# A change to a kernel

A Trainium2 kernel in Tile for eight cores. Each change is traced through the code before it is run; then its result is given, and at the end why.

## The inputs

From the reference program:

~~~python
kernel_name = 'mk_vit_tower_d1_tok_img768_r4_5b4ac8'
~~~

The reference program's inputs, by name, type and shape, before any split over the cores:

~~~text
x: bfloat16 [64, 3, 224, 224]
L0_tok_W_lin: bfloat16 [192, 768]
L0_tok_b_lin: bfloat16 [192]
L0_tok_cls_token: bfloat16 [1, 192]
L0_attn_Wq: bfloat16 [192, 192]
L0_attn_bq: bfloat16 [192]
L0_attn_Wk: bfloat16 [192, 192]
L0_attn_bk: bfloat16 [192]
L0_attn_Wv: bfloat16 [192, 192]
L0_attn_bv: bfloat16 [192]
L0_ffn_posembed: bfloat16 [16, 192]
L0_ffn_pos_w: bfloat16 [192, 192]
L0_ffn_pos_b: bfloat16 [192]
L0_ffn_gate_w: bfloat16 [192, 192]
L0_ffn_gate_b: bfloat16 [192]
L0_ffn_eg_w: bfloat16 [16, 96, 192]
L0_ffn_eu_w: bfloat16 [16, 96, 192]
L0_ffn_ed_w: bfloat16 [16, 192, 192]
L0_ffn_sg_w: bfloat16 [192, 384]
L0_ffn_su_w: bfloat16 [192, 384]
L0_ffn_sd_w: bfloat16 [384, 192]
L0_ffn_ln_g: bfloat16 [192]
L0_ffn_ln_b: bfloat16 [192]
L0_ffn_m1_w: bfloat16 [192, 192]
L0_ffn_m1_b: bfloat16 [192]
L0_ffn_m2_w: bfloat16 [192, 192]
L0_ffn_m2_b: bfloat16 [192]
~~~

## The kernel

This version passes the check below.

~~~python
import math
import concourse.bass as bass
import concourse.tile as tile
from concourse import mybir
from concourse.masks import make_identity
F32 = mybir.dt.float32
BF = mybir.dt.bfloat16
I32 = mybir.dt.int32
I16 = mybir.dt.int16
ALU = mybir.AluOpType
ACT = mybir.ActivationFunctionType
D = 192
C = 96
NIMG = 8
TOK = 197
T = NIMG * TOK
NT = T // 128
REM = T - NT * 128
E = 16
NLB = E * REM // 128
L0 = REM
PB = 11
HMAX = 13.9
HSTEP = HMAX / (1 << (PB - 1))
KMID = float(1 << 19)
KHALF = 519000.0
MAGIC = 12582912.0
PSLACK = 1200.0
KBUFS = 5
LANES = 3
XBUFS = 1
ATH = 1500.0
TTH = 2500.0
PTH = 1500.0
def input_shard_spec():
    return {"x": (("core_a", "core_b", "hbm"), None, None, None)}
def _stages(n, keep):
    st = []
    p = 1
    while p < n:
        k = p
        while k >= 1:
            prs = []
            for x in range(n):
                if k == p:
                    ok = (x // k) % 2 == 0
                else:
                    q = x % (2 * p)
                    ok = (q // k) % 2 == 1 and q + k < 2 * p
                if ok and x + k < n:
                    prs.append(x)
            moves = []
            prs = [x for x in prs if x // (2 * p) * 2 * p + p < n]
            if 2 * p > n:
                if k == p // 2:
                    moves = [x for x in prs if x >= keep]
                    prs = [x for x in prs if x < keep]
                elif k == p:
                    prs = [x for x in prs if x < n - p]
                else:
                    prs = [x for x in prs if x + k < n - (p - keep)]
            if prs:
                st.append((k, prs, moves))
            k //= 2
        p *= 2
    live = set(range(keep))
    res = []
    for k, prs, moves in reversed(st):
        both, mx, mn = [], [], []
        after = set(live)
        moves = [x for x in moves if x in live]
        live -= set(moves)
        mvsrc = {x + k for x in moves}
        for x in prs:
            a, b = x in live, (x + k) in live
            if a and b:
                both.append(x)
            elif a:
                mx.append(x)
            elif b:
                mn.append(x)
        for x in both + mx + mn:
            live.add(x)
            live.add(x + k)
        live |= mvsrc
        wrote = set(both) | set(mx) | {x + k for x in both + mn} | set(moves)
        res.append((k, both, mx, mn, sorted(after - wrote), moves))
    return res[::-1]
def _groups(xs):
    xs = sorted(xs)
    runs = []
    for x in xs:
        if runs and runs[-1][0] + runs[-1][1] == x:
            runs[-1][1] += 1
        else:
            runs.append([x, 1])
    def fold(items):
        out = []
        i = 0
        while i < len(items):
            x0, key = items[i]
            n, step = 1, 0
            j = i + 1
            while j < len(items) and items[j][1] == key:
                d = items[j][0] - items[j - 1][0]
                if n == 1:
                    step = d
                elif d != step:
                    break
                n += 1
                j += 1
            out.append((x0, (n, step if n > 1 else 0, key)))
            i = j
        return out
    l1 = fold([(x, r) for x, r in runs])
    l2 = fold(l1)
    res = []
    for x0, (no, so, (nm, sm, r)) in l2:
        res.append((x0, no, so, nm, sm, r))
    return res
STAGES = _stages(D, C)
def _split(both, share):
    n = len(both)
    want = int(n * share + 0.5)
    if want == 0:
        return n
    best = None
    for g in range(max(1, want * 3 // 4), min(n, want * 5 // 4 + 1) + 1):
        cost = len(_groups(both[:n - g])) * 69 + len(_groups(both[n - g:])) * 140 + abs(g - want) * 16
        if best is None or cost < best[0]:
            best = (cost, n - g)
    return best[1]
def _wires(t, g, b, shift=0):
    x0, no, so, nm, sm, r = g
    ap = [list(t.ap[0])]
    if no > 1:
        ap.append([so * b, no])
    if nm > 1:
        ap.append([sm * b, nm])
    ap.append([1, r * b])
    return bass.AP(t.tensor, t.offset + (x0 + shift) * b, ap)
def _plan(share):
    res = []
    for k, both, mx, mn, cp, mv in STAGES:
        nd = _split(both, share) if share > 0 else len(both)
        res.append((k, _groups(both + mx), _groups(both[:nd] + mn), _groups(both[nd:]), _groups(cp), _groups(mv)))
    return res
SHARES = (0.0, 0.15, 0.3, 0.45)
PLANS = {s: _plan(s) for s in SHARES}
def _gsize(gs):
    return sum(g[1] * g[3] * g[5] for g in gs)
def _cost(pl, b):
    k, gmx, gmn, ggp, gcp, gmv = pl
    dve = sum(70 + 1.04 * b * _gsize([g]) for g in gmx + gmn)
    pool = sum(250 + 4.48 * b * _gsize([g]) for g in ggp)
    return dve, pool
class _Meter:
    def __init__(self, eng, key, load):
        self._eng, self._key, self._load = eng, key, load
        self._fs = None
    def __getattr__(self, name):
        fn = getattr(self._eng, name)
        def call(*a, **k):
            o = k["out"] if "out" in k else a[0]
            n = 1
            for s in o.shape[1:]:
                n *= s
            if self._key == "T":
                lhs = a[1]
                c = 30 + n / 1.4 * (4 if lhs.dtype == F32 else 1)
            elif self._key == "P":
                c = 110 + n * (2.24 if name == "tensor_tensor" else 1.07)
            elif self._key == "A":
                c = 70 + 0.83 * n + (300 if "accum_out" in k else 0)
                fs = a[2] if len(a) > 2 else None
                if fs in (ACT.Exp, ACT.Silu) and fs != self._fs:
                    self._fs = fs
                    c += 1300
            else:
                c = 70 + 1.04 * n
            self._load[self._key] += c
            return fn(*a, **k)
        return call
NST = len(STAGES)
def kernel(tc, ins, outs):
    nc = tc.nc
    out = outs[0]
    busy = {"D": 0.0, "A": 0.0, "T": 0.0, "P": 0.0}
    V, A, P, PE_ = (_Meter(e, k, busy) for e, k in ((nc.vector, "D"), (nc.scalar, "A"), (nc.gpsimd, "P"), (nc.tensor, "T")))
    QA = nc.scalar
    from contextlib import ExitStack
    with ExitStack() as es:
        cp = es.enter_context(tc.sbuf_pool(name="const", bufs=1))
        wk = es.enter_context(tc.sbuf_pool(name="work", bufs=2))
        pp = es.enter_context(tc.psum_pool(name="ps", bufs=1))
        def ps(tag, shape, dt=F32, bufs=1):
            return pp.tile(shape, dt, name=tag, tag=tag, bufs=bufs)
        lp = es.enter_context(tc.sbuf_pool(name="left", bufs=1))
        pre_es = ExitStack()
        pre = pre_es.enter_context(tc.sbuf_pool(name="pre", bufs=1))
        ident = cp.tile([128, 128], BF, name="ident")
        make_identity(nc, ident[:])
        def warm(n):
            wps = ps("w", [128, 4, 128], F32, 2)
            for i in range(n):
                PE_.matmul(wps[:, i % 4, :], ident[:], ident[:], start=True, stop=True)
        warm(16)
        identf = cp.tile([128, 128], F32, name="identf")
        V.tensor_copy(out=identf[:], in_=ident[:])
        def load(name, shape, src, eng=None, dt=BF, pool=None):
            t = (pool or cp).tile(shape, dt, name=name)
            (eng or nc.sync).dma_start(out=t[:], in_=src)
            return t
        x = ins["x"]
        isq = 1.0 / math.sqrt(D)
        Xs = {}
        def loadx(n):
            X = wk.tile([C, 16 + 14 * 224], BF, name="X", bufs=XBUFS)
            Xs[n] = X
            P.memset(X[:, 0:16], 0.0)
            for c in range(3):
                src = x[n, c, :, :].rearrange("(pi si) w -> si pi w", si=16)
                nc.sync.dma_start(out=X[c * 16:c * 16 + 16, 16:].rearrange("p (a w) -> p a w", w=224), in_=src)
                nc.sync.dma_start(
                    out=X[48 + c * 16:64 + c * 16, 16:].rearrange("p (a w) -> p a w", w=224)[:, :, 0:216],
                    in_=src[:, :, 8:224],
                )
        kc = "(c p) f -> p c f"
        wl_nat = load("wl_nat", [C, 2, 768], ins["L0_tok_W_lin"].rearrange(kc, p=C), pool=pre)
        bc = cp.tile([33, D], BF, name="bc")
        V.memset(bc[:], 0.0)
        QA.dma_start(out=bc[0:1, :], in_=ins["L0_tok_b_lin"].rearrange("(o f) -> o f", o=1))
        QA.dma_start(out=bc[32:33, :], in_=ins["L0_tok_cls_token"][:, :])
        aux = cp.tile([33, 99], BF, name="aux")
        V.memset(aux[:], 0.0)
        V.memset(aux[0:1, 1:99], 1.0)
        V.memset(aux[32:33, 0:1], 1.0)
        wkvT = cp.tile([C + 1, 2, 2 * D], F32, name="wkvT")
        bkv = pre.tile([C + 1, 2 * D], BF, name="bkv")
        QA.dma_start(out=bkv[C:C + 1, 0:D], in_=ins["L0_attn_bk"].rearrange("(o f) -> o f", o=1))
        QA.dma_start(out=bkv[C:C + 1, D:2 * D], in_=ins["L0_attn_bv"].rearrange("(o f) -> o f", o=1))
        V.tensor_copy(out=wkvT[C:C + 1, 1, :], in_=bkv[C:C + 1, :])
        wkn = load("wkn", [C, 2, D], ins["L0_attn_Wk"].rearrange(kc, p=C), QA, pool=pre)
        wvn = load("wvn", [C, 2, D], ins["L0_attn_Wv"].rearrange(kc, p=C), QA, pool=pre)
        wq1b = pre.tile([C, 2, D + 1], BF, name="wq1b")
        QA.dma_start(out=wq1b[:, :, 0:D], in_=ins["L0_attn_Wq"].rearrange(kc, p=C))
        with nc.allow_non_contiguous_dma(reason="bias column"):
            QA.dma_start(out=wq1b[:, :, D:D + 1], in_=ins["L0_attn_bq"].rearrange("(c p o) -> p c o", p=C, o=1))
        loadx(0)
        wq1 = cp.tile([C, 2, D + 1], F32, name="wq1")
        P.tensor_copy(out=wq1[:], in_=wq1b[:])
        wT = cp.tile([C, 8, D], BF, name="wT")
        for c in range(2):
            p = ps("pa", [C, 8, C], BF, 3)
            v = wl_nat[:, c, :].rearrange("p (cs h s) -> p s h cs", h=2, s=8)
            wl_r = pre.tile([C, 8, 2, 48], BF, name="wl_r", bufs=2)
            for h in range(2):
                V.tensor_copy(out=wl_r[:, :, h, :], in_=v[:, :, h, :])
            for s in range(8):
                PE_.transpose(p[:, s, :], wl_r[:, s, :, :].rearrange("p h c -> p (h c)"), ident[0:C, 0:C])
            V.tensor_copy(out=wT[:, :, c * C:(c + 1) * C], in_=p[:])
        for wi, wn in enumerate((wkn, wvn)):
            p = ps("pa", [C, 2, D], BF, 3)
            for dc in range(2):
                for ec in range(2):
                    PE_.transpose(p[:, dc, ec * C:(ec + 1) * C], wn[:, ec, dc * C:(dc + 1) * C], ident[0:C, 0:C])
            V.tensor_copy(out=wkvT[0:C, :, wi * D:(wi + 1) * D], in_=p[:])
        warm(32)
        nhalf = cp.tile([128, 1], F32, name="nhalf")
        V.memset(nhalf[:], -0.5)
        first_aggr, last_aggr, last_patch = [None], [None], [None]
        def ln_multi(srcs, eps):
            res = []
            for src, m in srcs:
                st = wk.tile([128, 6], F32, name="st", bufs=4)
                mv = wk.tile([128, 2], F32, name="mv", bufs=4)
                rs = wk.tile([128, 1], F32, name="rs", bufs=4)
                nb = wk.tile([128, 1], F32, name="nb", bufs=4)
                V.bn_stats(st[0:m, :], src)
                last_aggr[0] = V.bn_aggr(mv[0:m, :], st[0:m, :])
                if first_aggr[0] is None:
                    first_aggr[0] = 0
                elif first_aggr[0] == 0:
                    first_aggr[0] = last_aggr[0]
                res.append((m, mv, rs, nb))
            yield
            for m, mv, rs, nb in res:
                P.tensor_scalar(out=rs[0:m, :], in0=mv[0:m, 1:2], scalar1=eps, scalar2=None, op0=ALU.add)
                P.tensor_tensor(out=rs[0:m, :], in0=rs[0:m, :], in1=nhalf[0:m, :], op=ALU.pow)
                P.tensor_scalar(out=nb[0:m, :], in0=mv[0:m, 0:1], scalar1=rs[0:m, :], scalar2=-1.0, op0=ALU.mult, op1=ALU.mult)
            yield
            return [(rs, nb) for m, mv, rs, nb in res]
        hnTs, codes, h2s, hbs, hls, K0s, KFs = {}, {}, {}, {}, {}, {}, {}
        code0 = []
        last_dma = [None]
        def PARTS(t):
            return [(0, NLB)] if t < 0 else [(0, E)]
        def rows_of(t):
            return REM if t < 0 else 128
        def pieces(g0, m):
            res = []
            a = g0
            while a < g0 + m:
                if a < L0:
                    t, c, e = -1, a, L0
                else:
                    t = (a - L0) // 128
                    c, e = (a - L0) % 128, L0 + (t + 1) * 128
                e = min(e, g0 + m)
                res.append((t, c, a - g0, e - a))
                a = e
            return res
        def slot(t):
            if t not in hnTs:
                nr = rows_of(t)
                sfx = "L" if t < 0 else ""
                nb = 1 if t < 0 else 4
                hnTs[t] = wk.tile([C + 1, 2, nr], F32, name="hnT" + sfx, bufs=nb)
                P.memset(hnTs[t][C:C + 1, 1, :], 1.0)
                if t >= 0:
                    codes[t] = wk.tile([nr, D], I32, name="code", bufs=nb)
                h2s[t] = wk.tile([nr, D], F32, name="h2t" + sfx, bufs=1 if t < 0 else 7)
        def image(n):
            if n not in Xs:
                loadx(n)
                yield
            X = Xs[n]
            xnT = wk.tile([C + 1, 2, TOK], F32, name="xnT", bufs=1)
            P.memset(xnT[C:C + 1, 1, :], 1.0)
            hps = [ps("h", [99, D], F32, 2) for _ in range(2)]
            kvs = []
            for k in range(2):
                m = 99 - k
                t0 = 99 * k
                hp = hps[k]
                PE_.matmul(hp[0:m, :], aux[:, k:99], bc[:], start=True, stop=False)
                for s in range(8):
                    o = s + 16 * t0
                    last_patch[0] = PE_.matmul(hp[0:m, :], X[:, o:o + 16 * (m - 1) + 1:16], wT[:, s, :], start=False, stop=(s == 7))
                yield
            if n == 0:
                img0.append(last_patch[0])
            yield
            if n + 1 < NIMG and XBUFS > 1:
                loadx(n + 1)
            MT = ((99, 0), (98, 99))
            lns = yield from ln_multi([(hps[k][0:m, :], m) for k, (m, t0) in enumerate(MT)], 1e-5)
            xns = []
            for k, (m, t0) in enumerate(MT):
                xn = wk.tile([99, D], F32, name="xn", tag="xhn", bufs=2)
                rs, nb = lns[k]
                A.activation(xn[0:m, :], hps[k][0:m, :], ACT.Identity, bias=nb[0:m, :], scale=rs[0:m, :])
                xns.append(xn)
            yield
            tps = []
            for k, (m, t0) in enumerate(MT):
                tp = ps("pa", [C, 2, 100], F32, 3)
                for c in range(2):
                    PE_.transpose(tp[:, c, 0:m], xns[k][0:m, c * C:(c + 1) * C], identf[0:m, 0:m])
                tps.append(tp)
            yield
            for k, (m, t0) in enumerate(MT):
                A.copy(xnT[0:C, :, t0:t0 + m], tps[k][:, :, 0:m])
            yield
            kps = []
            for k, (m, t0) in enumerate(MT):
                kp = ps("pa", [99, 2 * D], F32, 3)
                PE_.matmul(kp[0:m, :], xnT[0:C, 0, t0:t0 + m], wkvT[0:C, 0, :], start=True, stop=False)
                PE_.matmul(kp[0:m, :], xnT[0:C + 1, 1, t0:t0 + m], wkvT[:, 1, :], start=False, stop=True)
                kps.append(kp)
                yield
            for k, (m, t0) in enumerate(MT):
                kv = wk.tile([99, 2 * D], F32, name="kv", bufs=2)
                A.copy(kv[0:m, :], kps[k][0:m, :])
                kvs.append(kv)
            yield
            KV = ps("pa", [C, 2, D], F32, 3)
            for ec in range(2):
                for k in range(2):
                    m = 99 - k
                    PE_.matmul(KV[:, ec, :], kvs[k][0:m, ec * C:(ec + 1) * C], kvs[k][0:m, D:2 * D], start=(k == 0), stop=(k == 1))
            yield
            KVs = wk.tile([C, 2, D], F32, name="KVs", bufs=1)
            A.activation(KVs[:], KV[:], ACT.Copy, scale=isq)
            yield
            Mp = ps("pa", [C + 1, 2, D], F32, 3)
            for dc in range(2):
                for ec in range(2):
                    PE_.matmul(Mp[0:C + dc, dc, :], wq1[:, ec, dc * C:dc * C + C + dc], KVs[:, ec, :], start=(ec == 0), stop=(ec == 1))
            yield
            M = wk.tile([C + 1, 2, D], F32, name="M", bufs=1)
            A.copy(M[0:C, 0, :], Mp[0:C, 0, :])
            A.copy(M[:, 1, :], Mp[:, 1, :])
            yield
            for k in range(2):
                m = 99 - k
                t0 = 99 * k
                hp = hps[k]
                PE_.matmul(hp[0:m, :], xnT[0:C, 0, t0:t0 + m], M[0:C, 0, :], start=False, stop=False, skip_group_check=True)
                PE_.matmul(hp[0:m, :], xnT[:, 1, t0:t0 + m], M[:, 1, :], start=False, stop=True, skip_group_check=True)
                yield
            lns = yield from ln_multi([(hps[k][0:m, :], m) for k, (m, t0) in enumerate(MT)], 1e-5)
            hns, h2l, cds, tps = [], [], [], []
            for k, (m, t0) in enumerate(MT):
                for t, c, o, l in pieces(n * TOK + t0, m):
                    slot(t)
                rs, nb = lns[k]
                hn = wk.tile([99, D], F32, name="hn", tag="xhn", bufs=2)
                A.activation(hn[0:m, :], hps[k][0:m, :], ACT.Identity, bias=nb[0:m, :], scale=rs[0:m, :])
                h2 = wk.tile([99, D], F32, name="h2", bufs=2)
                A.copy(h2[0:m, :], hps[k][0:m, :])
                hns.append(hn)
                h2l.append(h2)
            yield
            for k, (m, t0) in enumerate(MT):
                cd = wk.tile([99, D], I32, name="cd", bufs=2)
                A.activation(cd[0:m, :], hns[k][0:m, :], ACT.Copy, scale=1.0 / HSTEP, bias=float(1 << (PB - 1)))
                tp = ps("pa", [C, 2, 100], F32, 3)
                for c in range(2):
                    PE_.transpose(tp[:, c, 0:m], hns[k][0:m, c * C:(c + 1) * C], identf[0:m, 0:m])
                cds.append(cd)
                if n == 0 and k == 0:
                    code0.append(cd)
                tps.append(tp)
            yield
            for k, (m, t0) in enumerate(MT):
                for t, c, o, l in pieces(n * TOK + t0, m):
                    A.copy(hnTs[t][0:C, :, c:c + l], tps[k][:, :, o:o + l])
                    if t >= 0:
                        nc.sync.dma_start(out=codes[t][c:c + l, :], in_=cds[k][o:o + l, :])
                    last_dma[0] = nc.sync.dma_start(out=h2s[t][c:c + l, :], in_=h2l[k][o:o + l, :])
            yield
        def drain(g):
            for _ in g:
                pass
        done_img = [1]
        img0 = []
        drain(image(0))
        patch0 = img0[0]
        with tc.issue_after(patch0.ins):
            posb = pre.tile([1, D], BF, name="posb")
            QA.dma_start(out=posb[:], in_=ins["L0_ffn_pos_b"].rearrange("(o f) -> o f", o=1))
            pemb = load("pemb", [E, D], ins["L0_ffn_posembed"][:, :], QA, pool=pre)
            posw = load("posw", [C, 2, D], ins["L0_ffn_pos_w"].rearrange(kc, p=C), QA, pool=pre)
            gatew = pre.tile([C + 1, 2, D], BF, name="gatew")
            QA.dma_start(out=gatew[0:C, :, :], in_=ins["L0_ffn_gate_w"].rearrange(kc, p=C))
            QA.dma_start(out=gatew[C:C + 1, 1, :], in_=ins["L0_ffn_gate_b"].rearrange("(o f) -> o f", o=1))
            ones1 = cp.tile([1, 128], BF, name="ones1")
            V.memset(ones1[:], 1.0)
            p = ps("w", [C, 2, E], BF, 2)
            for c in range(2):
                PE_.transpose(p[:, c, :], pemb[:, c * C:(c + 1) * C], ident[0:E, 0:E])
            pembT = pre.tile([C, 2, E], BF, name="pembT")
            V.tensor_copy(out=pembT[:], in_=p[:])
            pl = ps("w", [E, D], F32, 2)
            for c in range(2):
                PE_.matmul(pl[:], pembT[:, c, :], posw[:, c, :], start=(c == 0), stop=False)
            PE_.matmul(pl[:], ones1[0:1, 0:E], posb[:], start=False, stop=True)
            pmx = pre.tile([E, 1], F32, name="pmx")
            V.reduce_max(pmx[:], pl[:], axis=mybir.AxisListType.X)
            V.tensor_scalar(out=pmx[:], in0=pmx[:], scalar1=-1.0, scalar2=None, op0=ALU.mult)
            pe = pre.tile([E, D], F32, name="pe")
            psm = pre.tile([E, 1], F32, name="psm")
            A.activation(pe[:], pl[:], ACT.Exp, bias=pmx[:], accum_out=psm[:])
            V.reciprocal(psm[:], psm[:])
            V.tensor_scalar(out=pe[:], in0=pe[:], scalar1=psm[:], scalar2=None, op0=ALU.mult)
            pt = ps("w", [C, 2, E], F32, 2)
            for c in range(2):
                PE_.transpose(pt[:, c, :], pe[:, c * C:(c + 1) * C], identf[0:E, 0:E])
            peT = cp.tile([C + 1, 2, E], F32, name="peT")
            V.memset(peT[C:C + 1, :, :], 1.0)
            V.tensor_copy(out=peT[0:C, :, :], in_=pt[:])
            gbr = pre.tile([1, D], BF, name="gbr")
            QA.dma_start(out=gbr[:], in_=ins["L0_ffn_gate_b"].rearrange("(o f) -> o f", o=1))
            gm = pre.tile([C, 1], F32, name="gm")
            V.tensor_reduce(gm[:], gatew[0:C, :, :].rearrange("p c f -> p (c f)"), axis=mybir.AxisListType.X, op=ALU.max, apply_absolute_value=True)
            gmT = ps("w", [1, C], F32, 2)
            PE_.transpose(gmT[:], gm[:], identf[0:C, 0:C])
            g1 = pre.tile([1, 2], F32, name="g1")
            V.tensor_reduce(g1[:, 0:1], gmT[:], axis=mybir.AxisListType.X, op=ALU.max)
            V.tensor_reduce(g1[:, 1:2], gbr[:], axis=mybir.AxisListType.X, op=ALU.max, apply_absolute_value=True)
            V.scalar_tensor_tensor(out=g1[:, 0:1], in0=g1[:, 0:1], scalar=HMAX, in1=g1[:, 1:2], op0=ALU.mult, op1=ALU.add)
            V.tensor_scalar(out=g1[:, 0:1], in0=g1[:, 0:1], scalar1=1.0 / KHALF, scalar2=1e-20, op0=ALU.mult, op1=ALU.max)
            onesf = pre.tile([1, 128], F32, name="onesf")
            V.memset(onesf[:], 1.0)
            gpb = ps("w", [128, 1], F32, 2)
            PE_.matmul(gpb[:], onesf[:], g1[:, 0:1], start=True, stop=True)
            isc = cp.tile([128, 1], F32, name="isc")
            V.tensor_scalar(out=isc[:], in0=gpb[:], scalar1=1.0 / (1 << PB), scalar2=None, op0=ALU.mult)
            ks = pre.tile([128, 1], F32, name="ks")
            V.reciprocal(ks[:], gpb[:])
            V.tensor_scalar(out=peT[:], in0=peT[:], scalar1=ks[0:C + 1, :], scalar2=None, op0=ALU.mult)
            magic = cp.tile([1, 2 * D], BF, name="magic")
            V.memset(magic[:], MAGIC + KMID)
            rep = pre.tile([REM, E, REM], BF, name="rep")
            V.tensor_copy(out=rep[:], in_=ident[0:REM, 0:REM].unsqueeze(1).broadcast_to([REM, E, REM]))
        gwh = cp.tile([C + 1, 2, E, D], BF, name="gwh")
        gwl = cp.tile([C + 1, 2, E, D], BF, name="gwl")
        def gate_weights():
            for e in range(0, E, 4):
                for c in range(2):
                    q = C + c
                    f = pre.tile([C + 1, 4, D], F32, name="gwf", bufs=8)
                    V.tensor_tensor(
                        out=f[0:q],
                        in0=gatew[0:q, c, :].unsqueeze(1).broadcast_to([q, 4, D]),
                        in1=peT[0:q, c, e:e + 4].unsqueeze(2).broadcast_to([q, 4, D]),
                        op=ALU.mult,
                    )
                    A.copy(gwh[0:q, c, e:e + 4, :], f[0:q])
                    eng = P if c else V
                    eng.tensor_tensor(out=gwl[0:q, c, e:e + 4, :], in0=f[0:q], in1=gwh[0:q, c, e:e + 4, :], op=ALU.subtract)
        def kgen_left():
            hnT = hnTs[-1]
            hb = wk.tile([C + 1, 2, 128], BF, name="hb", bufs=6)
            P.tensor_copy(out=hb[0:C, :, 0:REM], in_=hnT[0:C, :, :])
            hbs[-1] = hb
            K = lp.tile([128, D, NLB], I32, name="KL", bufs=3)
            K0s[(-1, 0)] = K
            lT = pre.tile([C + 1, 2, E, REM], F32, name="lT")
            for c in range(2):
                q = C + c
                V.tensor_tensor(
                    out=lT[0:q, c, :, :],
                    in0=hnT[0:q, c, :].unsqueeze(1).broadcast_to([q, E, REM]),
                    in1=peT[0:q, c, :].unsqueeze(2).broadcast_to([q, E, REM]),
                    op=ALU.mult,
                )
            lh = pre.tile([C + 1, 2, E, REM], BF, name="lh")
            ll = pre.tile([C + 1, 2, E, REM], BF, name="ll")
            for c in range(2):
                q = C + c
                A.copy(lh[0:q, c], lT[0:q, c])
                V.tensor_tensor(out=ll[0:q, c], in0=lT[0:q, c], in1=lh[0:q, c], op=ALU.subtract)
            cf = pre.tile([REM, 2, D], BF, name="cf")
            V.tensor_copy(out=cf[:, 0, :], in_=code0[0][0:REM, :])
            V.tensor_tensor(out=cf[:, 1, :], in0=code0[0][0:REM, :], in1=cf[:, 0, :], op=ALU.subtract)
            lrow = pre.tile([128, NLB, D], I32, name="lrow")
            for j in range(NLB):
                cc = slice(j * 128, j * 128 + 128)
                cps = ps("w", [128, D], F32, 2)
                for c in range(2):
                    PE_.matmul(cps[:], rep[:].rearrange("p e r -> p (e r)")[:, cc], cf[:, c, :], start=(c == 0), stop=(c == 1))
                A.copy(lrow[:, j, :], cps[:])
                kp = ps("pa", [128, 2, D], F32, 3)
                for c in range(2):
                    q = C + c
                    for w in (lh, ll):
                        PE_.matmul(kp[:, 0, :], w[0:q, c].rearrange("p e r -> p (e r)")[:, cc], gatew[0:q, c, :], start=(c == 0 and w is lh), stop=False)
                PE_.matmul(kp[:, 0, :], ones1[:], magic[:, 0:D], start=False, stop=True)
                V.scalar_tensor_tensor(
                    out=K[:, :, j], in0=kp[:, 0, :].bitcast(I32), scalar=PB, in1=lrow[:, j, :],
                    op0=ALU.logical_shift_left, op1=ALU.bitwise_or)
        kgen_left()
        with tc.issue_after(first_aggr[0].ins):
            gate_weights()
        with tc.issue_after(last_dma[0].ins):
            egw = load("egw", [C, E, D], ins["L0_ffn_eg_w"].rearrange("e p f -> p e f"))
            euw = load("euw", [C, E, D], ins["L0_ffn_eu_w"].rearrange("e p f -> p e f"))
            edw = cp.tile([C, 2, E, D], BF, name="edw")
            for c in range(2):
                nc.sync.dma_start(out=edw[:, c, :, :], in_=ins["L0_ffn_ed_w"][:, c * C:(c + 1) * C, :].rearrange("e p f -> p e f"))
            sgw = load("sgw", [C, 2, 2 * D], ins["L0_ffn_sg_w"].rearrange(kc, p=C))
            suw = load("suw", [C, 2, 2 * D], ins["L0_ffn_su_w"].rearrange(kc, p=C))
            sdw = load("sdw", [C, 4, D], ins["L0_ffn_sd_w"].rearrange(kc, p=C))
            m1w = load("m1w", [C, 2, D], ins["L0_ffn_m1_w"].rearrange(kc, p=C), pool=pre)
            m2w = cp.tile([C + 1, 2, D], BF, name="m2w")
            nc.sync.dma_start(out=m2w[0:C, :, :], in_=ins["L0_ffn_m2_w"].rearrange(kc, p=C))
            nc.sync.dma_start(out=m2w[C:C + 1, 1, :], in_=ins["L0_ffn_m2_b"].rearrange("(o f) -> o f", o=1))
            lng = cp.tile([C, 2], BF, name="lng")
            lnb = cp.tile([C, 2], BF, name="lnb")
            m1b = cp.tile([C, 2], BF, name="m1b")
            with nc.allow_non_contiguous_dma(reason="per-feature vectors"):
                nc.sync.dma_start(out=lng[:], in_=ins["L0_ffn_ln_g"].rearrange("(c p) -> p c", p=C))
                nc.sync.dma_start(out=lnb[:], in_=ins["L0_ffn_ln_b"].rearrange("(c p) -> p c", p=C))
                nc.sync.dma_start(out=m1b[:], in_=ins["L0_ffn_m1_b"].rearrange("(c p) -> p c", p=C))
        m1g = cp.tile([C, 2, D], BF, name="m1g")
        for c in range(2):
            V.tensor_scalar(out=m1g[:, c, :], in0=m1w[:, c, :], scalar1=lng[:, c:c + 1], scalar2=None, op0=ALU.mult)
        m1bias = cp.tile([C, 2], F32, name="m1bias")
        pb = ps("w", [C, 2], F32, 2)
        for mc in range(2):
            for c in range(2):
                PE_.matmul(pb[:, mc:mc + 1], m1w[:, c, mc * C:(mc + 1) * C], lnb[:, c:c + 1], start=(c == 0), stop=(c == 1))
        V.tensor_tensor(out=m1bias[:], in0=pb[:], in1=m1b[:], op=ALU.add)
        pre_es.close()
        sp = es.enter_context(tc.sbuf_pool(name="sort", bufs=1))
        def kgen(t, pi):
            e0, B = PARTS(t)[pi]
            hnT = hnTs[t]
            if pi == 0:
                hb = wk.tile([C + 1, 2, 128], BF, name="hb", bufs=6)
                hl = wk.tile([C + 1, 2, 128], BF, name="hl", bufs=2)
                P.memset(hb[C:C + 1, 1, :], 1.0)
                P.memset(hl[C:C + 1, 1, :], 0.0)
                A.copy(hb[0:C, :, :], hnT[0:C, :, :])
                yield
                P.tensor_tensor(out=hl[0:C, :, :], in0=hnT[0:C, :, :], in1=hb[0:C, :, :], op=ALU.subtract)
                hbs[t] = hb
                hls[t] = hl
                yield
            hb, hl = hbs[t], hls[t]
            K = sp.tile([128, D, B], I32, name="K0", bufs=1)
            K0s[(t, pi)] = K
            kps = {}
            for i in range(0, B + 4, 2):
                if i < B:
                    kp = ps("pa", [128, 2, D], F32, 3)
                    e = e0 + i
                    for c in range(2):
                        q = C + c
                        for a, w in ((hb, gwh), (hb, gwl), (hl, gwh)):
                            PE_.matmul(kp[:], a[0:q, c, :], w[0:q, c, e:e + 2, :], start=(c == 0 and a is hb and w is gwh), stop=False)
                    PE_.matmul(kp[:], ones1[:], magic[:], start=False, stop=True)
                    kps[i] = kp
                j = i - 2
                cb = codes[t][:].unsqueeze(2).broadcast_to([128, D, 2])
                if 0 <= j < B:
                    pk = kps.pop(j)
                    pv = pk[:].rearrange("p b w -> p w b")
                    if t <= 0:
                        V.scalar_tensor_tensor(
                            out=K[:, :, j:j + 2], in0=pk[:].bitcast(I32).rearrange("p b w -> p w b"), scalar=PB, in1=cb,
                            op0=ALU.logical_shift_left, op1=ALU.bitwise_or)
                    else:
                        A.activation(K[:, :, j:j + 2], pv, ACT.Copy, scale=float(1 << PB), bias=-MAGIC * (1 << PB))
                j = i - 4
                if 0 <= j < B and t > 0:
                    P.tensor_tensor(out=K[:, :, j:j + 2], in0=K[:, :, j:j + 2], in1=cb, op=ALU.add)
                yield
        def sort(t, pi, share):
            left = t < 0
            B = PARTS(t)[pi][1]
            src = K0s.pop((t, pi))
            for si in range(NST):
                best = SHARES[0]
                if share():
                    alone = len(active) < 2
                    for s in SHARES[1:]:
                        cd, cpl = _cost(PLANS[s][si], B)
                        if busy["P"] + cpl <= busy["D"] + (0.8 * cd - 300 if alone else cd + PSLACK):
                            best = s
                k, gmx, gmn, ggp, gcp, gmv = PLANS[best][si]
                if si == NST - 1:
                    dst = sp.tile([128, C, B], I32, name="KF", bufs=1)
                elif left:
                    dst = lp.tile([128, D, B], I32, name="KL", bufs=3)
                else:
                    dst = sp.tile([128, D, B], I32, name="K", bufs=KBUFS)
                sf = src[:].bitcast(F32)
                df = dst[:].bitcast(F32)
                si_, di_ = src[:], dst[:]
                for g in ggp:
                    P.tensor_tensor(out=_wires(di_, g, B, k), in0=_wires(si_, g, B), in1=_wires(si_, g, B, k), op=ALU.add)
                for g in gmx:
                    V.tensor_tensor(out=_wires(df, g, B), in0=_wires(sf, g, B), in1=_wires(sf, g, B, k), op=ALU.max)
                last = t == NT - 1 and len(active) < 2
                for gl, sh in ((gcp, 0), (gmv, k)):
                    for g in gl:
                        if last:
                            V.tensor_copy(out=_wires(df, g, B), in_=_wires(sf, g, B, sh))
                        else:
                            A.copy(_wires(df, g, B), _wires(sf, g, B, sh))
                for g in gmn:
                    V.tensor_tensor(out=_wires(df, g, B, k), in0=_wires(sf, g, B), in1=_wires(sf, g, B, k), op=ALU.min)
                for g in ggp:
                    o = _wires(di_, g, B, k)
                    P.tensor_tensor(out=o, in0=o, in1=_wires(di_, g, B), op=ALU.subtract)
                src = dst
                if si == NST - 1:
                    KFs[(t, pi)] = dst
                yield
        def post(t):
            left = t < 0
            nrow = rows_of(t)
            cols = slice(0, L0) if left else slice(L0 + t * 128, L0 + t * 128 + 128)
            hb = hbs.pop(t)
            y = ps("y", [128, D], F32, 1)
            fast = t == NT - 1
            sa = wk.tile([C, 4, 128], BF, name="sa", bufs=1)
            su = wk.tile([C, 4, 128], BF, name="su", tag="su", bufs=1)
            spl = []
            for wi, ww in enumerate((sgw, suw)):
                sps = ps("w", [C, 4, 128], F32, 2)
                for mc in range(4):
                    for c in range(2):
                        PE_.matmul(sps[:, mc, 0:nrow], ww[:, c, mc * C:(mc + 1) * C], hb[0:C, c, 0:nrow], start=(c == 0), stop=(c == 1))
                spl.append(sps)
                yield
            for wi, sps in enumerate(spl):
                A.activation((sa, su)[wi][:, :, 0:nrow], sps[:, :, 0:nrow], (ACT.Silu, ACT.Copy)[wi])
                yield
            P.tensor_tensor(out=sa[:, :, 0:nrow], in0=sa[:, :, 0:nrow], in1=su[:, :, 0:nrow], op=ALU.mult)
            yield
            for mc in range(4):
                PE_.matmul(y[0:nrow, :], sa[:, mc, 0:nrow], sdw[:, mc, :], start=(mc == 0), stop=False)
            for pi, (ee, B) in enumerate(PARTS(t)):
                NE = E if left else B
                while (t, pi) not in KFs:
                    yield
                KF = KFs.pop((t, pi))
                nk = wk.tile([128, E], F32, name="nk")
                P.tensor_scalar(out=nk[:, 0:B], in0=KF[:, 0, :], scalar1=isc[:], scalar2=-1.0, op0=ALU.mult, op1=ALU.mult)
                yield
                ex = wk.tile([128, C, E], BF, name="ex", bufs=1)
                hq = wk.tile([128, C, E], BF, name="hq", tag="hq", bufs=1)
                sm = wk.tile([128, E], F32, name="sm")
                rb = wk.tile([128, E], BF, name="rb")
                uT = wk.tile([C, E * 128], BF, name="uT", bufs=1)
                groups = [slice(0, 8), slice(8, 16)] if fast else [slice(0, B)]
                for gs in groups:
                    nb_ = gs.stop - gs.start
                    for b in range(gs.start, gs.stop):
                        A.activation(ex[:, :, b], KF[:, :, b], ACT.Exp, bias=nk[:, b:b + 1], scale=isc[:], accum_out=sm[:, b:b + 1])
                        if b % 2 == 1:
                            yield
                    V.tensor_scalar(out=KF[:, :, gs], in0=KF[:, :, gs], scalar1=(1 << PB) - 1, scalar2=None, op0=ALU.bitwise_and)
                    V.reciprocal(sm[:, gs], sm[:, gs])
                    V.tensor_copy(out=rb[:, gs], in_=sm[:, gs])
                    if not fast:
                        yield
                    A.activation(hq[:, :, gs], KF[:, :, gs], ACT.Copy, scale=HSTEP, bias=-HSTEP * (1 << (PB - 1)))
                    V.tensor_tensor(out=ex[:, :, gs], in0=ex[:, :, gs], in1=rb[:, gs].unsqueeze(1).broadcast_to([128, C, nb_]), op=ALU.mult)
                    if fast:
                        V.tensor_tensor(out=ex[:, :, gs], in0=ex[:, :, gs], in1=hq[:, :, gs], op=ALU.mult)
                    else:
                        yield
                        for i in range(4):
                            w4 = slice(24 * i, 24 * i + 24)
                            P.tensor_tensor(out=ex[:, w4, gs], in0=ex[:, w4, gs], in1=hq[:, w4, gs], op=ALU.mult)
                            yield
                tpl = []
                for b0 in range(0, B, 8):
                    w = min(8, B - b0)
                    tp = ps("w", [C, 8, 128], BF, 2)
                    for j in range(w):
                        PE_.transpose(tp[:, j, :], ex[:, :, b0 + j], ident[:])
                    tpl.append((b0, w, tp))
                    yield
                for i, (b0, w, tp) in enumerate(tpl):
                    if fast and i == 0:
                        V.tensor_copy(out=uT[:, b0 * 128:(b0 + w) * 128], in_=tp[:, 0:w, :].rearrange("p a b -> p (a b)"))
                    else:
                        A.copy(uT[:, b0 * 128:(b0 + w) * 128], tp[:, 0:w, :].rearrange("p a b -> p (a b)"))
                    yield
                gps, avs, sgs = {}, {}, {}
                for e in range(NE + 3):
                    if e < NE:
                        gp = ps("w", [C, 4, 128], F32, 2)
                        for wi, ww in enumerate((egw, euw)):
                            for mc in range(2):
                                PE_.matmul(gp[:, 2 * wi + mc, 0:nrow], ww[:, ee + e, mc * C:(mc + 1) * C], uT[:, e * nrow:(e + 1) * nrow], start=True, stop=True)
                        gps[e] = gp
                    if 1 <= e <= NE:
                        gp = gps.pop(e - 1)
                        sg = wk.tile([C, 2, 128], BF, name="sg", bufs=3)
                        A.activation(sg[:, :, 0:nrow], gp[:, 0:2, 0:nrow], ACT.Silu)
                        if fast:
                            uu = gp[:, 2:4, :]
                        else:
                            uu = wk.tile([C, 2, 128], BF, name="uu", bufs=3)
                            A.copy(uu[:, :, 0:nrow], gp[:, 2:4, 0:nrow])
                        sgs[e - 1] = (sg, uu)
                    lag = 1 if fast else 2
                    if lag <= e <= NE + lag - 1:
                        sg, uu = sgs.pop(e - lag)
                        av = wk.tile([C, 2, 128], BF, name="av", bufs=3)
                        (V if fast else P).tensor_tensor(out=av[:, :, 0:nrow], in0=sg[:, :, 0:nrow], in1=uu[:, :, 0:nrow], op=ALU.mult)
                        avs[e - lag] = av
                    if e >= 3:
                        av = avs.pop(e - 3)
                        for mc in range(2):
                            PE_.matmul(y[0:nrow, :], av[:, mc, 0:nrow], edw[:, mc, ee + e - 3, :], start=False, stop=(ee + e - 3 == E - 1 and mc == 1))
                    yield
            yield
            ((rs, nb),) = yield from ln_multi([(y[0:nrow, :], nrow)], 1e-6)
            z = wk.tile([128, D], BF, name="z", bufs=1)
            A.activation(z[0:nrow, :], y[0:nrow, :], ACT.Identity, bias=nb[0:nrow, :], scale=rs[0:nrow, :])
            yield
            tp = ps("w", [C, 2, 128], BF, 2)
            for c in range(2):
                PE_.transpose(tp[:, c, 0:nrow], z[0:nrow, c * C:(c + 1) * C], ident[0:nrow, 0:nrow])
            yield
            zT = wk.tile([C, 4, 128], BF, name="zT", tag="su", bufs=1)[:, 0:2, :]
            A.copy(zT[:, :, 0:nrow], tp[:, :, 0:nrow])
            yield
            mp = ps("w", [C, 2, 128], F32, 2)
            sT = wk.tile([C + 1, 2, 128], BF, name="sT", bufs=1)
            P.memset(sT[C:C + 1, 1, :], 1.0)
            for mc in range(2):
                for c in range(2):
                    PE_.matmul(mp[:, mc, 0:nrow], m1g[:, c, mc * C:(mc + 1) * C], zT[:, c, 0:nrow], start=(c == 0), stop=(c == 1))
            yield
            for mc in range(2):
                A.activation(sT[0:C, mc, 0:nrow], mp[:, mc, 0:nrow], ACT.Silu, bias=m1bias[:, mc:mc + 1])
            yield
            op = ps("w", [128, D], F32, 2)
            PE_.matmul(op[0:nrow, :], sT[0:C, 0, 0:nrow], m2w[0:C, 0, :], start=True, stop=False)
            PE_.matmul(op[0:nrow, :], sT[:, 1, 0:nrow], m2w[:, 1, :], start=False, stop=True)
            yield
            ob = wk.tile([128, D], BF, name="ob", bufs=1)
            V.tensor_tensor(out=ob[0:nrow, :], in0=op[0:nrow, :], in1=h2s[t][:], op=ALU.add)
            yield
            every = wk.tile([128, 8, D], BF, name="every", tag="hq", bufs=1)
            with tc.collective(replica_groups=[list(range(8))], shared_outs=[every[0:nrow]], sems=1) as cc:
                (recv,) = cc.sems
                cc.remote_dma_broadcast_einops(every[0:nrow], ob[0:nrow, :], remote_sem=recv, repeat="R p f -> S p R f")
                cc.wait_inc(recv, 16, acquire=[every[0:nrow]])
            of = out[:, :, :].rearrange("(r n) t f -> r (n t) f", r=8)
            nc.sync.dma_start(out=of[:, cols, :].rearrange("r p f -> p r f"), in_=every[0:nrow])
            yield
        units = [(t, pi) for t in range(NT) for pi in range(len(PARTS(t)))]
        ready = set()
        def prep_all():
            for i, (t, pi) in enumerate(units):
                need = -(-(L0 + (t + 1) * 128) // TOK)
                while done_img[0] < need:
                    n = done_img[0]
                    done_img[0] += 1
                    yield from image(n)
                while i > 0 and units[i - 1] in K0s:
                    yield
                yield from kgen(t, pi)
                ready.add((t, pi))
        def step(g, n):
            for _ in range(n):
                if g is None:
                    return None
                try:
                    next(g)
                except StopIteration:
                    return None
            return g
        active = {}
        posts = []
        share = lambda: True
        active[(-1, 0)] = sort(-1, 0, lambda: False)
        prg = prep_all()
        half = NST // LANES
        tail_post = []
        nxt = 0
        since = 0
        ET = mybir.EngineType
        ORDER = {ET.PE, ET.Activation, ET.DVE, ET.Pool}
        def room():
            return busy["A"] < busy["D"] + ATH and busy["T"] < busy["D"] + TTH and busy["P"] < busy["D"] + PTH
        while active or posts or nxt < len(units) or not tail_post:
            if nxt < len(units) and len(active) < LANES and (since >= half or nxt == 0 or not active):
                u = units[nxt]
                if (since >= NST // 2 + 2 and len(active) < 2) or not active:
                    while u not in ready:
                        prg = step(prg, 1)
                if u in ready:
                    if nxt == 0:
                        es.enter_context(tc.manual_schedule(engines=ORDER))
                    active[u] = sort(*u, share)
                    nxt += 1
                    since = 0
            since += 1
            if nxt == len(units) and not posts and not tail_post and list(active) in ([], [(NT - 1, 0)]):
                tail_post.append(1)
                posts.append(post(NT - 1))
            for u in list(active) + ([None] if len(active) < LANES else []):
                for q in "ATP":
                    busy[q] = max(busy[q], busy["D"])
                if u is not None:
                    step(active[u], 1)
                    if u in KFs:
                        step(active.pop(u), 1)
                        if u[0] < NT - 1:
                            posts.append(post(u[0]))
                if nxt == 0 or not active or room():
                    prg = step(prg, 1)
                for _ in range(2 if active else 1):
                    if posts and (not active or room() or (nxt == len(units) and len(active) < 2)):
                        if step(posts[0], 1) is None:
                            posts.pop(0)
~~~

## The check

Each version is built for the chip and then run in the instruction-level simulator with its race detector on. The run must end, and the outputs must be finite and agree with the reference within bounds. A version can fail by a data race, a semaphore race, a deadlock, NaN or inf, wrong values, a read of memory that it has not written, or a refusal by the build. The simulator fills memory that was never written with NaN and refuses most reads of bytes that still belong to an earlier tile. Tile gives a tile its slot at its first write; tiles of one tag take their slots in the order in which the code first writes them, while other ready work may be reordered; a deadlock over slots is found when the kernel is built.

## Change 1, to the kernel above

~~~diff
--- before.py
+++ after.py
@@ -29,9 +29,9 @@
 KBUFS = 5
 LANES = 3
 XBUFS = 1
-ATH = 1500.0
-TTH = 2500.0
-PTH = 1500.0
+ATH = 2000.0
+TTH = 4000.0
+PTH = 2500.0
 def input_shard_spec():
     return {"x": (("core_a", "core_b", "hbm"), None, None, None)}
 def _stages(n, keep):
@@ -158,6 +158,10 @@
     def __init__(self, eng, key, load):
         self._eng, self._key, self._load = eng, key, load
         self._fs = None
+    _done = {}
+    @staticmethod
+    def _sorts(x):
+        return x.tensor.name.startswith(("K_", "KF", "KL"))
     def __getattr__(self, name):
         fn = getattr(self._eng, name)
         def call(*a, **k):
@@ -178,13 +182,26 @@
                     c += 1300
             else:
                 c = 70 + 1.04 * n
-            self._load[self._key] += c
+            if name == "tensor_tensor" and k.get("op") == ALU.pow:
+                c += 350
+            ld = self._load
+            start = ld[self._key]
+            if not self._sorts(o):
+                for x in list(a[1:]) + [v for q, v in k.items() if q != "out"]:
+                    t = getattr(x, "tensor", None)
+                    if t is not None and not self._sorts(x):
+                        when, who = self._done.get(t.name, (0.0, None))
+                        if who not in (None, self._key):
+                            start = max(start, when + 100)
+            ld[self._key] = start + c
+            self._done[o.tensor.name] = (ld[self._key], self._key)
             return fn(*a, **k)
         return call
 NST = len(STAGES)
 def kernel(tc, ins, outs):
     nc = tc.nc
     out = outs[0]
+    _Meter._done = {}
     busy = {"D": 0.0, "A": 0.0, "T": 0.0, "P": 0.0}
     V, A, P, PE_ = (_Meter(e, k, busy) for e, k in ((nc.vector, "D"), (nc.scalar, "A"), (nc.gpsimd, "P"), (nc.tensor, "T")))
     QA = nc.scalar
@@ -293,6 +310,8 @@
         hnTs, codes, h2s, hbs, hls, K0s, KFs = {}, {}, {}, {}, {}, {}, {}
         code0 = []
         last_dma = [None]
+        kf_live = []
+        posts = []
         def PARTS(t):
             return [(0, NLB)] if t < 0 else [(0, E)]
         def rows_of(t):
@@ -628,6 +647,15 @@
                 if 0 <= j < B and t > 0:
                     P.tensor_tensor(out=K[:, :, j:j + 2], in0=K[:, :, j:j + 2], in1=cb, op=ALU.add)
                 yield
+        def step(g, n):
+            for _ in range(n):
+                if g is None:
+                    return None
+                try:
+                    next(g)
+                except StopIteration:
+                    return None
+            return g
         def sort(t, pi, share):
             left = t < 0
             B = PARTS(t)[pi][1]
@@ -642,6 +670,10 @@
                             best = s
                 k, gmx, gmn, ggp, gcp, gmv = PLANS[best][si]
                 if si == NST - 1:
+                    while kf_live:
+                        if step(posts[0], 1) is None:
+                            posts.pop(0)
+                    kf_live.append(t)
                     dst = sp.tile([128, C, B], I32, name="KF", bufs=1)
                 elif left:
                     dst = lp.tile([128, D, B], I32, name="KL", bufs=3)
@@ -720,6 +752,8 @@
                     if not fast:
                         yield
                     A.activation(hq[:, :, gs], KF[:, :, gs], ACT.Copy, scale=HSTEP, bias=-HSTEP * (1 << (PB - 1)))
+                    if gs is groups[-1]:
+                        kf_live.pop()
                     V.tensor_tensor(out=ex[:, :, gs], in0=ex[:, :, gs], in1=rb[:, gs].unsqueeze(1).broadcast_to([128, C, nb_]), op=ALU.mult)
                     if fast:
                         V.tensor_tensor(out=ex[:, :, gs], in0=ex[:, :, gs], in1=hq[:, :, gs], op=ALU.mult)
@@ -822,17 +856,7 @@
                     yield
                 yield from kgen(t, pi)
                 ready.add((t, pi))
-        def step(g, n):
-            for _ in range(n):
-                if g is None:
-                    return None
-                try:
-                    next(g)
-                except StopIteration:
-                    return None
-            return g
         active = {}
-        posts = []
         share = lambda: True
         active[(-1, 0)] = sort(-1, 0, lambda: False)
         prg = prep_all()
~~~

### Trace

1. Hunks in the order of the diff.
 - `ATH`, `TTH`, `PTH` rise to 2000, 4000 and 2500. They are read only by `room()`, so they alter the interleaving of generators.
 - `_Meter` gains `_done` and `_sorts`.
 - `call` adds 350 for `pow`, takes a start time from other engines' finish times, and reads `o.tensor.name` and `x.tensor.name`.
 - `kernel` resets `_Meter._done`.
 - `kf_live` and `posts` are created early.
 - `step` moves above `sort`.
 - The last stage of `sort` steps posts while `kf_live` is non-empty, then appends `t` before the tile `KF` (pool `sort`, one buffer).
 - `post` pops `kf_live` after the `hq` activation of its last group.
 - The later `step` and `posts = []` are removed.
 No shape, PSUM tag, semaphore or pool size changes.

2. Do the new attribute reads hold? Every metered call passes a sliced output: `wps[:, i % 4, :]`, `f[0:q]`, `_wires(...)`, `pe[:]`. An access pattern carries `.tensor` (`_wires` itself uses `t.tensor`), and a handle has a name. Floats, enums and booleans among the inputs reach `getattr(x, "tensor", None)` and give None. `_done` and `_sorts` are class attributes, so the fallback `__getattr__` is not entered for them. The pair `(0.0, None)` unpacks into `when, who`. If a name prefix fails to match, as for `K0`, only an estimate changes. This closes.

3. Are the closures bound in time? `step`, `kf_live` and `posts` exist before any `sort` body runs. `active` is still assigned before `sort` is stepped. No second `posts = []` remains to split the list, so the main loop and `sort` share one object. This closes.

4. Can `posts[0]` be indexed on an empty list? First trip: `sort(-1)` reaches stage NST-1 with `kf_live == []`, appends -1, writes `KF`, sets `KFs[(-1, 0)]` and yields. In the same loop turn `if u in KFs` runs and `posts.append(post(-1))` follows. No other sort is stepped in between, so whenever `kf_live` holds t, `post(t)` is queued, except for t = 11.
 Sorts start in unit order and each is stepped once per turn over the same NST stages, so they finish in order. Unit 11 is the last, and no sort meets `kf_live == [11]`.

5. Does the `while kf_live` loop end? Middle trip: `sort(5)` at its last stage finds `[4]`. `posts` may be `[post(3), post(4)]`. `post(3)` has already popped its own entry, runs to its end and is popped from the list. Then `post(4)` passes `while (t, pi) not in KFs`, since its key is set, and runs to `kf_live.pop()`.
 Last trip: could `posts[0]` be `post(11)`, spinning on its own missing KF? It is added under `not posts` with `active` empty or only unit 11. By then `post(10)` has ended, so `kf_live` is empty when `sort(11)` arrives. If posts are still present, `post(11)` is not queued yet. The loop ends in both cases.

6. Does a generator re-enter itself? `sort` is stepped from the main loop and steps a post; a post never steps a sort or another post. No re-entry occurs.

7. Is the pop placed after every read of `KF`? Reads of `KF` in `post` are `nk`, the `ex` exponentials, the in-place `bitwise_and`, and the `hq` copy. With `fast` there are two groups, and `gs is groups[-1]` holds only for the second object. The pop follows the last `hq` copy. So the next first write of `KF` is traced after all accesses of the earlier one. Under `manual_schedule`, where four engines keep trace order, the one-buffer tag cannot wait on an instruction placed later. The ordering semaphore itself is Tile's.

8. Do looser thresholds let preparation run past other tags? `kgen(t)` waits while `units[i - 1] in K0s`, so it begins after `sort(t-1)` has traced its first stage; `K0` with one buffer is free then. With three lanes, `sort(t-4)` has finished, hence `post(t-5)` is past its `hq`. `hb` (six, the left tile among them) needs the tile of unit t-6, whose post has ended. `hnT` and `code` (four): images for unit 5 reach token 985, tile 7, which needs tile 3; `kgen(4)` is already traced. For unit 8 they reach tile 10 and need tile 6; `kgen(7)` is traced.

9. Question: `h2t` has seven buffers, and tile 7 needs the slot of tile 0, read by the last add of `post(0)`. Images for unit 5 start after `sort(3)` starts, which promises only that `sort(0)` finished. The write of tile 7 may therefore be traced before that add.
 The write is `nc.sync.dma_start`, and SP is not in `ORDER`, so it can be deferred while other ready work goes on. What in the four ordered engines depends on it? The scratch `h2` (two buffers) is rewritten by `A.copy` in image 5. Image 5 serves unit 7 and starts after `kgen(6)`, so after `sort(5)` starts; then `sort(2)` has finished, `post(1)` is past `hq`, and `post(0)` is wholly traced. No cycle. Tile 10 against tile 3 gives the same: image 7 needs `sort(8)` started, `sort(5)` finished, `post(3)` ended. The new gate itself closes this.

10. Tags shared between images and posts are `st`, `mv`, `rs`, `nb` with four buffers. An image holds two and the one running post holds one, so three are live. `pa` and `h` belong to the preparation generator, `w` and `y` to posts after the prologue. Each of those users is serial. No PSUM group is split across two users.

11. Can the scheduler loop spin? Active sorts are stepped every turn whatever `room()` says. With none active, `not active` lets posts and preparation go, and the forced `while u not in ready` finds the prior K0 popped. `busy` may jump through `start`, but engines behind D are raised to D and D grows with each sort. It terminates.

12. Do values change? The meters choose another entry of `SHARES`. Every plan covers the same pairs: maximum on V, and either minimum on V or sum minus maximum on Pool over int32. For the Pool form, the Trainium skill gives an exact wrapping add for 32-bit integers; it states no such rule for subtract, an operation already in each non-zero plan. Which engine does a pair does not alter the result. The stop flags and the collective are untouched, and each core traces the same order.

13. Weighing: the riskiest new access is the first write of `KF` by a following sort, closed by `kf_live.pop()` after the `hq` read and by the `while kf_live` gate. The next is the deferred `h2t` write, closed by step 9. The residue is slot behaviour under a changed interleaving. The forecast is that the version passes.

Verdict before the run: it passes the check (chance of passing: 85 in 100).

### Result

The version passed the check.

## Why change 1 passed

A near version deadlocked:

~~~text
concourse.bass_interp.DeadlockException: Deadlock detected!
Tile KF_4263 (needed by I-4264, InstTensorTensor from kernel.py::198) is waiting for a slot of tag 'KF' (without tag= or offset=, a tile's tag is its name) of pool 'sort' (bufs=1); all of that tag's slots are held by KF_3556.
If the tiles on a line above must be live at the same time, raise bufs= for their tag or give some of them another tag.
Core 0, ins I-4267, InstTensorTensor from kernel.py::198 deadlocked waiting for instruction I-4265, InstTensorTensor from kernel.py::198 to start in instruction I-4267
[cut]
~~~

From that version to this one:

~~~diff
--- before.py
+++ after.py
@@ -30,7 +30,7 @@
 LANES = 3
 XBUFS = 1
-ATH = 1500.0
-TTH = 2500.0
-PTH = 1500.0
+ATH = 2000.0
+TTH = 4000.0
+PTH = 2500.0
 def input_shard_spec():
     return {"x": (("core_a", "core_b", "hbm"), None, None, None)}
@@ -311,4 +311,6 @@
         code0 = []
         last_dma = [None]
+        kf_live = []
+        posts = []
         def PARTS(t):
             return [(0, NLB)] if t < 0 else [(0, E)]
@@ -646,4 +648,13 @@
                     P.tensor_tensor(out=K[:, :, j:j + 2], in0=K[:, :, j:j + 2], in1=cb, op=ALU.add)
                 yield
+        def step(g, n):
+            for _ in range(n):
+                if g is None:
+                    return None
+                try:
+                    next(g)
+                except StopIteration:
+                    return None
+            return g
         def sort(t, pi, share):
             left = t < 0
@@ -660,4 +671,8 @@
                 k, gmx, gmn, ggp, gcp, gmv = PLANS[best][si]
                 if si == NST - 1:
+                    while kf_live:
+                        if step(posts[0], 1) is None:
+                            posts.pop(0)
+                    kf_live.append(t)
                     dst = sp.tile([128, C, B], I32, name="KF", bufs=1)
                 elif left:
@@ -738,4 +753,6 @@
                         yield
                     A.activation(hq[:, :, gs], KF[:, :, gs], ACT.Copy, scale=HSTEP, bias=-HSTEP * (1 << (PB - 1)))
+                    if gs is groups[-1]:
+                        kf_live.pop()
                     V.tensor_tensor(out=ex[:, :, gs], in0=ex[:, :, gs], in1=rb[:, gs].unsqueeze(1).broadcast_to([128, C, nb_]), op=ALU.mult)
                     if fast:
@@ -840,15 +857,5 @@
                 yield from kgen(t, pi)
                 ready.add((t, pi))
-        def step(g, n):
-            for _ in range(n):
-                if g is None:
-                    return None
-                try:
-                    next(g)
-                except StopIteration:
-                    return None
-            return g
         active = {}
-        posts = []
         share = lambda: True
         active[(-1, 0)] = sort(-1, 0, lambda: False)
~~~

The weakest place is `KF`, one buffer in pool `sort`, which every sort rewrites at its last stage. Rule, from the code and the message: a one-slot tag is freed only after all accesses of its earlier tile. With `manual_schedule(engines=ORDER)` four engines keep trace order, so none of those accesses may be traced behind a write of the next tile on the same ordered engine.

`while kf_live:` in `sort` steps `posts[0]` until the earlier post runs `kf_live.pop()`. That line follows the last `hq` activation, after the `nk`, `ex` and `bitwise_and` accesses. Only then is the new `KF` allocated and written.

The near version has the same meter but no gate, and 1500/2500/1500 in `room()`. There `KF_4263`, needed by I-4264, waits while `KF_3556` holds the only slot. By the rule above, some access of the earlier post was then traced behind the new stage's writes in the fixed order; which one is not shown. The in-place `bitwise_and`, behind the stage's maximum on the Vector queue, is one candidate. The message calls I-4264 only a tensor-tensor instruction, which a sort stage issues on both Pool and Vector, and the part shown does not name the blocked reader. Tile found this cycle before any program existed.

The kernel before the change had no gate either: only pacing, through `room()` and the old load figures, let posts finish early enough. The looser thresholds alone, without the gate, were not run.

On a chip. No chip run of this version is shown, and a pass in the simulator leaves that open.

The trace in hindsight. Steps 5 and 7 decided it: the gate ends because the earlier post is at or near the head of `posts`, and the pop follows every `KF` access. The recounts hold: unit 5 needs 5 images, 985 tokens, up to tile 7; unit 8 needs 7 images, up to tile 10; three lanes mean `sort(2)` has finished once `sort(5)` starts. Step 9 relies on SP work being reorderable, since SP is not in `ORDER`; the pass settles that doubt, and the slot doubt of step 13, for this interleaving. Exactness of the Pool subtract, left open in step 12, is not measured by the pass, which shows only that the outputs stay within bounds in the simulator.

To carry over. When cost estimates pace generators that share a one-buffer tag under a fixed engine order, check that every access of the old tile is traced before the new tile's first write by an explicit gate, and that the gate's loop can always reach its release.
